# A change to a kernel

A Trainium2 kernel in raw Bass. Each change is traced through the code before it is run; then its result is given, and at the end why.

## The inputs

From the reference program:

~~~python
kernel_name = 'mk_decoder_postln_d1_seqx_r2_0c94f0'
~~~

The reference program's inputs, by name, type and shape:

~~~text
x: float32 [8, 1024, 512]
ctx_2048: float32 [8, 64, 1024]
mask_BxS2_if0: int32 [8, 64]
L0_attn_proj_mat: float32 [32, 128]
L0_attn_Wq: float32 [512, 512]
L0_attn_bq: float32 [512]
L0_attn_Wk: float32 [512, 512]
L0_attn_bk: float32 [512]
L0_attn_Wv: float32 [512, 512]
L0_attn_bv: float32 [512]
L0_attn_Wo: float32 [512, 512]
L0_attn_bo: float32 [512]
L0_xattn_W_in: float32 [512, 512]
L0_xattn_b_in: float32 [512]
L0_xattn_g_res: float32 [512]
L0_xattn_g_init: float32 [1024]
L0_ffn_weight: float32 [512, 512]
L0_ffn_bias: float32 [512]
~~~

## The kernel

This version passes the check below. Parts that the changes do not touch are left out, as marked.

~~~python
from contextlib import ExitStack
import numpy as np
import concourse.bass as bass
from concourse import mybir
from concourse.alu_op_type import AluOpType as ALU
F32 = mybir.dt.float32
F32R = mybir.dt.float32r
BF16 = mybir.dt.bfloat16
I32 = mybir.dt.int32
ACT = mybir.ActivationFunctionType
AX_X = mybir.AxisListType.X
P = 128
BATCH, SEQ, D = 8, 1024, 512
HEADS, DH, MAP = 16, 32, 128
PATCHES, DCTX = 64, 1024
KD = D // P
CHUNK = 512
TPC = CHUNK // P
CHUNKS = SEQ // CHUNK
HPG = P // DH
GROUPS = HEADS // HPG
UNIT = 1024
KPAIRS = CHUNKS * GROUPS
PAIRS_A = 2 * KPAIRS
START = 10
HALVES = 2
TPH = TPC // HALVES
ROW = D + 1
RMS_COL = D
LN_EPS = 1e-5
RMS_EPS = 1e-5
ROUND = 12582912.0
TWO_PI = float(np.nextafter(np.float32(2 * np.pi), np.float32(0)))
HALF_PI = float(np.float32(np.pi / 2))
TURNS = 1.0 / (2 * np.pi * np.sqrt(DH))
BLOCK = 32
FP6_MAX = 7.5
SCALE_MIN = 1e-30
NBLK = D // BLOCK
FP6_ROUND = 1.5 * 2.0 ** 20
EXPONENT = 0x7F800000
MAGNITUDE = 0x7FFFFFFF
NEVER = 2.0 ** 20
class Order:
    def __init__(self, steps, left, tail=None, first=None):
        self.full = {s: n for n, s in enumerate(steps)}
        self.first = {s: n for n, s in enumerate(s for s in first or steps if s not in left and s in self.full)}
        self.tail = {s: n for n, s in enumerate(s for s in tail or steps if s in left and s in self.full)}
        self.n, self.left, self.left_over = len(steps), len(self.tail), left
    def place(self, mode, step, back=0):
        if back:
            assert self.first[step] == self.full[step] - self.left
            return self.full[step] - self.left - self.n
        if mode == "first":
            return self.first[step]
        if mode == "tail":
            return self.tail[step] - self.left
        return self.full[step] - self.left
    def of(self, mode, step, by):
        return self.place(mode, step, back=by in self.left_over and step not in self.left_over)
    def at(self, i, mode, step, back=0):
        return i * self.n + self.place(mode, step, back)
    def ring(self, mode, step, depth):
        assert self.n % depth == 0 and self.left % depth == 0
        return self.place(mode, step) % depth
def wait(eng, sem, value):
    if isinstance(value, int) and value <= 0:
        return
    eng.wait_ge(sem, value)
def attention_steps():
    K = lambda c, g: ("k", c, g)
    Q = lambda c, g: ("q", c, g)
    V = lambda c, t: ("v", c, t)
    W = lambda c, t: ("wo", c, t)
# ... lines 75 to 81 left out
    after = {
        10: [sin(10), Q(1, 0), cos(10), out(9)],
        11: [sin(11), Q(1, 1), cos(11), V(0, 0), out(10)],
        12: [sin(12), Q(1, 2), cos(12), out(11), W(0, 0), W(0, 1)],
        13: [sin(13), W(0, 2), W(0, 3), cos(13), Q(1, 3), out(12)],
        14: [sin(14), K(0, 0), cos(14), stats(0), V(0, 1), V(0, 2), out(13)],
# ... lines 88 to 105 left out
    after = {
        0: [K(0, 1), sin(0), K(0, 2), cos(0), V(0, 0), V(0, 1)],
        1: [sin(1), K(0, 3), cos(1), V(0, 2), V(0, 3), V(1, 0), kv(0)],
        2: [sin(2), K(1, 0), cos(2), V(1, 1), V(1, 2), kv(1)],
    }
    first = [K(0, 0)]
# ... lines 112 to 114 left out
    after = {
        10: [wf(0), sin(10), Q(1, 0), wf(1), cos(10), out(9)],
        11: [sin(11), Q(1, 1), wf(2), cos(11), out(10)],
        12: [sin(12), Q(1, 2), cos(12), out(11), W(0, 0), W(0, 1)],
        13: [sin(13), W(0, 2), W(0, 3), cos(13), Q(1, 3), stats(0), out(12)],
        14: [sin(14), wf(3), cos(14), out(13), norm(0, 0), norm(0, 1)],
# ... lines 121 to 127 left out
def attention(nc, x, xT, WqT, bq, WkT, bk, WvT, bv, WoT, bo, proj, eye, lens, triangle, WinT, g_res, Wf,
              b_in, g_init, decay, places, ctx_in, kept, normed):
    steps, left, tail, first = attention_steps()
    assert {s for s in steps if s not in left} == set(first)
    GEMM = ("k", "q", "v", "wo", "kvt")
# ... lines 133 to 138 left out
    with ctx:
        sb = lambda name, shape, dt=F32: ctx.enter_context(nc.sbuf_tensor(name, shape, dt))
        ps = lambda name, shape: ctx.enter_context(nc.psum_tensor(name, shape, F32))
        sem = lambda name: ctx.enter_context(nc.semaphore(name))
# ... lines 143 to 179 left out
        product_done, bank_free, hi_ready = sem("product_done"), sem("bank_free"), sem("hi_ready")
# ... lines 181 to 190 left out
        bias_in, const_in, zeroed, proj_in, scaled = sem("bias_in"), sem("const_in"), sem("zeroed"), sem("proj_in"), sem("scaled")
# ... lines 192 to 217 left out
        BIASES, CONSTS = 16 * len(bias_loads), 16 * len(const_loads)
# ... lines 219 to 221 left out
        LAST = BATCH
        LN_STEPS = 8
# ... lines 224 to 227 left out
        def batch_of(i, step):
            return i - 1 if step in left else i
        def steps_of(mode):
            return {"tail": tail, "first": first, "loop": steps}[mode]
# ... lines 232 to 234 left out
            def load_xt(k):
                wait(sp, x_split, k)
                sp.dma_start(kept.xt_raw[:], xT_v[k]).then_inc(xt_loaded, 16)
            def load_x(k):
                if isinstance(k, int) and k == 0:
                    sp.wait_ge(w_split["o"], 1)
                for h in range(HALVES):
                    wait(sp, stored[h], 16 * k)
                    sp.dma_start(res[:, in_half(h), 0:D], x_v[k][:, in_half(h), :]).then_inc(x_loaded[h], 16)
            def store(k):
                for h in range(HALVES):
                    sp.wait_ge(normed_ready, HALVES * k + h + 1)
                    sp.dma_start(normed_v[k][:, in_half(h), :], res[:, in_half(h), :]).then_inc(stored[h], 16)
# ... lines 248 to 307 left out
            def add_bias(k):
                if isinstance(k, int) and k == 0:
                    pool.wait_ge(const_in, CONSTS)
                for h in range(HALVES):
                    pool.wait_ge(x_loaded[h], 16 * (k + 1))
                    for t in range(h * TPH, h * TPH + TPH):
                        last = pool.tensor_tensor(res[:, t, 0:D], res[:, t, 0:D], bo_all[:], ALU.add)
                    last.then_inc(x_biased, 1)
# ... lines 316 to 319 left out
                def step(n, instruction):
                    instruction.then_inc(ln_step, 1)
                    pool.wait_ge(ln_step, base + n)
# ... lines 323 to 332 left out
            def round_weight():
                pool.wait_ge(wf_step, 6)
                pool.tensor_tensor(wq, wf_grid[:], wround, ALU.add).then_inc(wf_moved, 1)
                pool.wait_ge(wf_moved, 1)
                pool.tensor_tensor(wq, wq, wround, ALU.subtract).then_inc(wf_moved, 1)
                pool.wait_ge(wf_moved, 2)
                pool.tensor_tensor(wf_grid[:], wq, wf_grid[:], ALU.subtract).then_inc(wf_moved, 1)
            def dequantise_weight():
                pool.wait_ge(wf_step, 8)
                pool.tensor_tensor(wq, wq, wf_grid[:], ALU.subtract).then_inc(wf_moved, 1)
                pool.wait_ge(wf_moved, 4)
                pool.tensor_tensor(in_blocks(wf_grid), in_blocks(wq), per_block(wscale), ALU.mult).then_inc(wf_moved, 1)
# ... lines 345 to 373 left out
        def _(pe):
            def product(out, left_hi, left_lo, right_hi, right_lo):
                for n in range(KD):
                    pe.matmul(out, left_hi(n), right_hi(n), start=(n == 0), stop=False)
                    pe.matmul(out, left_hi(n), right_lo(n), start=False, stop=False)
                    last = pe.matmul(out, left_lo(n), right_hi(n), start=False, stop=(n == KD - 1))
                return last
            def key_phases(hi, lo):
                for t in range(TPC):
                    tok = slice(t * P, t * P + P)
                    for n, (st, pr) in enumerate(((hi, proj_hi), (lo, proj_hi), (hi, proj_lo))):
                        for h in range(HPG):
                            rows = slice(DH * h, DH * h + DH)
                            last = pe.matmul(phases[:, h, tok], st[rows, tok], pr[rows, h % 2, :], start=(n == 0), stop=(n == 2))
                return last
            def query_phases(hi, lo):
                for n, (st, pr) in enumerate(((hi, proj_hi), (lo, proj_hi), (hi, proj_lo))):
                    for h in range(HPG):
                        rows = slice(DH * h, DH * h + DH)
                        last = pe.matmul(phases[:, h, :], pr[rows, h % 2, :], st[rows, :], start=(n == 0), stop=(n == 2))
                return last
            def batch(i, mode):
                def freed(*places):
                    wait(pe, bank_free, i * order.n + max(places) + 1)
                for s in steps_of(mode):
# ... lines 399 to 412 left out
                    if kind in ("k", "q"):
# ... lines 414 to 416 left out
                        product(b[:], lambda m: whi[kind][:, m, cols], lambda m: wlo[kind][:, m, cols],
                                lambda m: xt_hi[c][:, m, :], lambda m: xt_lo[c][:, m, :]).then_inc(product_done, 1)
                    elif kind == "v":
                        _, c, t = s
                        freed(n - 2)
                        rows = slice(t * P, t * P + P)
                        product(b[:], lambda m: xt_hi[c][:, m, rows], lambda m: xt_lo[c][:, m, rows],
                                lambda m: whi["v"][:, m, :], lambda m: wlo["v"][:, m, :]).then_inc(product_done, 1)
                    elif kind == "phase":
                        w = s[1]
# ... lines 427 to 449 left out
                    elif kind == "kvt":
                        pe.wait_ge(kv_saved, 2 * i + s[1] + 1)
                        freed(n - 2)
                        for half in range(2):
                            for g in range(2):
                                to = (2 * half + g) * P
                                last = pe.transpose(b[:, to:to + P], kv_rows[:, 2 * s[1] + g, half * MAP:half * MAP + MAP], ident[:])
                        last.then_inc(product_done, 1)
                    elif kind == "out":
                        w = s[1]
# ... lines 460 to 473 left out
                    elif kind == "wo":
# ... lines 475 to 478 left out
                        product(b[:], lambda m: att_hi[:, m, rows], lambda m: att_lo[:, m, rows],
                                lambda m: whi["o"][:, m, :], lambda m: wlo["o"][:, m, :]).then_inc(product_done, 1)
                    elif kind == "ends":
                        pe.wait_ge(lens_ready, 1)
                        pe.wait_ge(out_free, out_order.at(i, mode, ("out", PAIRS_A - 1)) + 1)
                        pe.matmul(kv_sum[0:PATCHES, 0, 0:BATCH], triangle_sb[:], lens_f[:], start=True, stop=True).then_inc(ends_summed, 1)
                    elif kind == "repeats":
                        pe.wait_ge(ends_step, 5)
                        pe.matmul(ends_rows, all_ones[:], spread.rearrange("p b q -> p (b q)"), start=True, stop=True).then_inc(ends_spread, 1)
                    elif kind == "wf" and s[1] == 5:
                        pe.wait_ge(wf_moved, 5)
# ... lines 490 to 499 left out
        def _(act):
            def batch(i, mode):
                for s in steps_of(mode):
# ... lines 503 to 532 left out
                    elif kind in ("k", "q"):
                        _, c, g = s
                        b = bank[order.ring(mode, s, 2)]
                        w = (0 if kind == "k" else KPAIRS) + c * GROUPS + g
                        act.wait_ge(product_done, order.at(i, mode, s) + 1)
                        wait(act, phase_ready, PAIRS_A * batch_of(i, s) + w - 1)
                        act.activation(stack_hi[w % 2][:], b[:], ACT.Identity, bias=bias[kind][:, g:g + 1]).then_inc(hi_ready, 1)
# ... lines 540 to 551 left out
            for to, of in bias_loads:
                act.dma_start(to, of).then_inc(bias_in, 16)
            act.wait_ge(xt_loaded, 16)
            for n in range(KD):
                last = act.activation(xt_hi[0][:, n, :], kept.xt_raw[:, n, :], ACT.Identity)
            last.then_inc(split_hi, 1)
            for to, of in const_loads:
                act.dma_start(to, of).then_inc(const_in, 16)
            act.wait_ge(bias_in, BIASES)
            batch(0, "first")
            with act.Fori(1, LAST) as i:
# ... lines 563 to 565 left out
        def _(dve):
            def split_weight(n, m):
                dve.wait_ge(w_in[m], 16)
                dve.tensor_copy(whi[m][:], stage[m]).then_inc(w_hi_done, 1)
                dve.wait_ge(w_hi_done, n + 1)
                dve.tensor_tensor(wlo[m][:], stage[m], whi[m][:].bitcast(F32), ALU.subtract).then_inc(w_split[m], 1)
            def quantise_weight(n):
                if n == 0:
                    dve.wait_ge(const_in, CONSTS)
                    dve.tensor_copy(lens_f[:], lens_i[:]).then_inc(lens_ready, 1)
                    dve.wait_ge(wf_in, 16)
                    dve.tensor_reduce(wscale[:], in_blocks(wf_grid), AX_X, ALU.max, apply_absolute_value=True).then_inc(wf_step, 1)
                    dve.wait_ge(wf_step, 1)
                    dve.tensor_scalar(wscale[:], wscale[:], 1.0 / FP6_MAX, SCALE_MIN, ALU.mult, ALU.max).then_inc(wf_step, 1)
                    dve.wait_ge(wf_step, 2)
                    dve.reciprocal(winv[:], wscale[:]).then_inc(wf_step, 1)
                elif n == 1:
                    dve.wait_ge(wf_step, 3)
                    dve.tensor_tensor(in_blocks(wf_grid), in_blocks(wf_grid), per_block(winv), ALU.mult).then_inc(wf_step, 1)
                elif n == 2:
                    dve.wait_ge(wf_step, 4)
                    dve.wait_ge(feat_used, KPAIRS * BATCH)
                    dve.tensor_scalar(wround.bitcast(I32), wf_grid[:].bitcast(I32), EXPONENT, None, ALU.bitwise_and).then_inc(wf_step, 1)
                    dve.wait_ge(wf_step, 5)
                    dve.tensor_scalar(wround, wround, 1.0, FP6_ROUND, ALU.max, ALU.mult).then_inc(wf_step, 1)
                elif n == 3:
                    dve.wait_ge(wf_moved, 3)
                    dve.scalar_tensor_tensor(wf_grid[:], wround, 2.0 ** -4 / FP6_ROUND, wf_grid[:], ALU.mult, ALU.is_equal).then_inc(wf_step, 1)
                elif n == 4:
                    dve.wait_ge(wf_step, 7)
                    dve.scalar_tensor_tensor(wf_grid[:], wround, 2.0 ** -3 / FP6_ROUND, wf_grid[:], ALU.mult, ALU.mult).then_inc(wf_step, 1)
            def batch(i, mode):
                for s in steps_of(mode):
# ... lines 599 to 607 left out
                    if kind == "phase":
                        w = s[1]
                        for p in range(2):
                            f = feat[2 * (w % 2) + p]
                            dve.wait_ge(rounded, 2 * (PAIRS_A * own + w) + p + 1)
                            dve.scalar_tensor_tensor(f[:, 0, :], f[:, 0, :], ROUND, phases[:, 2 * p:2 * p + 2, :].rearrange("p h n -> p (h n)"),
                                                     ALU.subtract, ALU.subtract).then_inc(frac_ready, 1)
                    elif kind == "sin":
                        w = s[1]
# ... lines 617 to 621 left out
                    elif kind in ("k", "q"):
# ... lines 623 to 625 left out
                        dve.scalar_tensor_tensor(stack_lo[w % 2][:], b[:], bias[kind][:, g:g + 1], stack_hi[w % 2][:].bitcast(F32),
                                                 ALU.add, ALU.subtract).then_inc(bank_free, 1)
                    elif kind == "v":
                        _, c, t = s
                        dve.wait_ge(product_done, n + 1)
                        if mode != "first":
                            dve.wait_ge(feat_used, KPAIRS * (i - 1) + GROUPS * c + GROUPS)
                        dve.tensor_tensor(v[c][:, t, :], b[:], bv_all[:], ALU.add).then_inc(bank_free, 1)
                    elif kind == "kvsave":
                        pair = slice(2 * s[1], 2 * s[1] + 2)
                        dve.wait_ge(feat_used, KPAIRS * i + GROUPS + 2 + 2 * s[1])
                        dve.tensor_scalar(kv_rows[:, pair, :], kv_sum[:, pair, :], 1.0 / MAP, None, ALU.mult).then_inc(kv_saved, 1)
                    elif kind == "kvt":
                        dve.wait_ge(product_done, n + 1)
                        dve.tensor_copy(kv_cols[:, :, 2 * s[1] * P:2 * (s[1] + 1) * P],
                                        b[:].rearrange("p (f n) -> p f n", f=2)).then_inc(bank_free, 1)
                    elif kind == "out":
# ... lines 643 to 645 left out
                        dve.tensor_tensor(att_lo[:, g, :], out_part[w % len(out_part)], att_hi[:, g, :].bitcast(F32),
                                          ALU.subtract).then_inc(out_free, 1)
                    elif kind == "wo":
                        _, c, t = s
                        k = 2 * own + c
                        dve.wait_ge(product_done, n + 1)
                        dve.wait_ge(x_biased, HALVES * k + t // TPH + 1)
                        last = dve.tensor_tensor(res[:, t, 0:D], b[:], res[:, t, 0:D], ALU.add)
# ... lines 654 to 672 left out
                    elif kind == "wf":
                        for m in range(KD):
                            dve.wait_ge(wf_hi_done, m + 1)
                            dve.tensor_tensor(wlo["v"][:, m, :], wf_bank[m], whi["v"][:, m, :].bitcast(F32), ALU.subtract).then_inc(wf_split, 1)
                    elif kind == "win":
                        for m in range(KD):
                            dve.wait_ge(win_hi_done, m + 1)
                            dve.scalar_tensor_tensor(wlo["k"][:, m, :], win_stage[:, m, :], g_res_col[:, m:m + 1],
                                                     whi["k"][:, m, :].bitcast(F32), ALU.mult, ALU.subtract).then_inc(win_split, 1)
                    elif kind == "ends":
                        dve.wait_ge(ends_summed, 1)
                        dve.tensor_scalar(ends[:], kv_sum[0:PATCHES, 0, 0:BATCH], -1.0, None, ALU.add).then_inc(ends_step, 1)
                        dve.wait_ge(ends_step, 1)
                        dve.tensor_scalar(wrapped[:], ends[:], 0.0, float(SEQ), ALU.is_lt, ALU.mult).then_inc(ends_step, 1)
                        dve.wait_ge(ends_step, 2)
                        dve.tensor_tensor(ends[:], ends[:], wrapped[:], ALU.add).then_inc(ends_step, 1)
                        dve.wait_ge(ends_step, 3)
                        dve.tensor_copy(all_ones[:], ones_row[:].to_broadcast([PATCHES, PATCHES])).then_inc(ends_step, 1)
                        dve.tensor_tensor(spread, ident[0:PATCHES, 0:PATCHES].unsqueeze(1).to_broadcast([PATCHES, BATCH, PATCHES]),
                                          ends[:].unsqueeze(2).to_broadcast([PATCHES, BATCH, PATCHES]), ALU.mult).then_inc(ends_step, 1)
                    elif kind == "repeats":
                        dve.wait_ge(ends_spread, 1)
                        dve.tensor_tensor(equal, ends_rows.rearrange("p (b q) -> p b q", b=BATCH),
                                          ends[:].unsqueeze(2).to_broadcast([PATCHES, BATCH, PATCHES]), ALU.is_equal).then_inc(ends_step, 1)
                        dve.wait_ge(ends_step, 6)
                        dve.tensor_tensor(equal, equal, triangle_sb[:].unsqueeze(1).to_broadcast([PATCHES, BATCH, PATCHES]),
                                          ALU.subtract).then_inc(ends_step, 1)
                        dve.wait_ge(ends_step, 7)
                        dve.tensor_reduce(repeats[:], equal, AX_X, ALU.max).then_inc(ends_step, 1)
# ... lines 702 to 714 left out
            dve.wait_ge(proj_in, 16 * HPG)
            dve.tensor_scalar(pstage[:], pstage[:], TURNS, None, ALU.mult).then_inc(scaled, 1)
            dve.wait_ge(scaled, 1)
            dve.tensor_copy(proj_hi[:], pstage[:]).then_inc(proj_hi_done, 1)
            dve.wait_ge(proj_hi_done, 1)
            dve.tensor_tensor(proj_lo[:], pstage[:], proj_hi[:].bitcast(F32), ALU.subtract).then_inc(proj_split, 1)
            dve.wait_ge(bias_in, BIASES)
            batch(0, "first")
            with dve.Fori(1, LAST) as i:
                batch(i, "loop")
            batch(LAST, "tail")
PAIR = 2
TILES = range(PAIR)
PAIRS = BATCH * SEQ // (PAIR * P)
PPB = SEQ // (PAIR * P)
BODY_BATCHES = 2
BODY = BODY_BATCHES * PPB
BODIES = PAIRS // BODY
LIN, SCALE, QUANT, BACK, FFN = 1, 2, 3, 3, 4
RING = BODY
# ... lines 735 to 764 left out
OF_BATCH = ("select", "count", "choose", "patch", "table")
def slot_steps(mode, s):
    lag = {"lin": LIN, "scale": SCALE, "quant": QUANT, "back": BACK, "ffn": FFN}
    batch_pair = 0 if mode == "first" and s == 0 else PPB * (s // PPB + 1)
    of = lambda what: batch_pair if what in OF_BATCH else s - lag.get(what, 0)
    steps = [(what, of(what), *tile) for what, *tile in slot_order(mode, s)]
    return [x for x in steps if mode != "last" or x[0] not in OF_BATCH or x[1] < BODY]
def context_and_quantised(nc, normed, ctx_in, bf, kept, out):
    slots = {mode: [slot_steps(mode, s) for s in range(FFN if mode == "tail" else BODY)] for mode in ("first", "loop", "last", "tail")}
    GEMM = ("lin", "turn", "ffn", "back")
    every = {mode: [x for slot in slots[mode] for x in slot] for mode in slots}
    left = {x for x in every["loop"] if x[1] < 0}
    def order_of(*kinds):
        return Order([x for x in every["loop"] if x[0] in kinds], left, every["tail"], every["first"])
    GEMM = ("lin", "turn", "ffn", "back")
    order = order_of(*GEMM)
    hi_order = order_of("turn", "back")
    ctx = ExitStack()
    with ctx:
        sb = lambda name, shape, dt=F32: ctx.enter_context(nc.sbuf_tensor(name, shape, dt))
        ps = lambda name, shape: ctx.enter_context(nc.psum_tensor(name, shape, F32))
        sem = lambda name: ctx.enter_context(nc.semaphore(name))
        win_hi, win_lo, wf_hi, wf_lo, ident, ends = kept.win_hi, kept.win_lo, kept.wf_hi, kept.wf_lo, kept.ident, kept.ends
        b_in_all, g_init_all, decay, patch_of_row = kept.kv_cols[:, 0, :], kept.kv_cols[0:PATCHES, 1, :], kept.decay, kept.patch_of_row
        bf_all = sb("bf_all", [P, D])
        places_sb = kept.kv_rows[0:PATCHES, :, :].rearrange("p g m -> p (g m)")
        ones = sb("ones", [PATCHES, P], BF16)
        minus_half = sb("minus_half", [P, 2 * PAIR])
        eps4 = sb("eps4", [P, 2 * PAIR])
        rms_eps = sb("rms_eps", [PATCHES, 1])
        sums = [sb(f"sums{r}", [P, 2 * PAIR]) for r in range(2)]
        var = sb("var", [P, 2 * PAIR])
        bank = [ps(f"bank2_{r}", [P, D]) for r in range(4)]
        counts = ps("counts", [P, SEQ])
        table_sum = ps("table_sum", [P, D])
        constants = ps("constants", [P, PAIR * NBLK + 2 * PAIR])
        least, nothing = constants[:, 0:PAIR * NBLK], constants[:, PAIR * NBLK:]
        bias_in, const_set = sem("bias_in"), sem("const_set")
        xs = [*kept.first_rows, *(sb(f"xs{r}", [P, PAIR, ROW])[:] for r in range(len(kept.first_rows), RING))]
        turn_hi = [sb(f"turn_hi{n}", [P, KD * P], F32R) for n in TILES]
        turn_lo = [sb(f"turn_lo{n}", [P, KD * P], F32R) for n in TILES]
        back_hi = [sb(f"back_hi{n}", [P, KD * P], F32R) for n in TILES]
        back_lo = [sb(f"back_lo{n}", [P, KD * P], F32R) for n in TILES]
# ... lines 808 to 816 left out
        rstd = sb("rstd", [P, 2 * PAIR])
        shift = sb("shift", [P, 2 * PAIR])
        at_end = sb("at_end", [PATCHES, SEQ], BF16)
        chosen = [sb(f"chosen{b}", [P, SEQ], F32R) for b in range(BODY_BATCHES)]
        context = kept.fold[0:PATCHES, :]
        squares = sb("squares", [PATCHES, DCTX])
        shifted_square, mean_square, ctx_inv = sb("shifted_square", [PATCHES, 1]), sb("mean_square", [PATCHES, 1]), sb("ctx_inv", [PATCHES, 1])
        patch = sb("patch", [PATCHES, D])
        table = sb("table", [P, D])
        table_parts = [sb(f"table_parts{b}", [P, D], F32R) for b in range(BODY_BATCHES)]
        x_loaded, context_in = kept.x_loaded, kept.context_in
        stored = [sem(f"stored2_{r}") for r in range(RING)]
        product_done, bank_free, hi_ready = sem("product2_done"), sem("bank2_free"), sem("hi2_ready")
        at_end_ready, square_shifted, mean_square_ready, ctx_inv_ready = sem("at_end_ready"), sem("square_shifted"), sem("mean_square_ready"), sem("ctx_inv_ready")
        patch_ready, counted = sem("patch_ready"), sem("counted")
        chosen_ready, table_done, table_read, table_hi, table_ready = sem("chosen_ready"), sem("table_done"), sem("table_read"), sem("table_hi"), sem("table_ready")
        peak_ready, scale_known, scale_ready, y_ready = sem("peak_ready"), sem("scale_known"), sem("scale_ready"), sem("y_ready")
        exponent_ready, grid_ready, rounded, q_ready, d_ready = sem("exponent_ready"), sem("grid_ready"), sem("rounded2"), sem("q_ready"), sem("d_ready")
        biased, means_ready, var_ready, shifted_ready = sem("biased2"), sem("means_ready"), sem("var_ready"), sem("shifted_ready")
        rstd_ready, shift_ready, normed2, normed3 = sem("rstd_ready"), sem("shift_ready"), sem("normed2"), sem("normed3")
        normed_v = normed.rearrange("(n l p) d -> n p l d", p=P, l=PAIR)
        out_v = out.rearrange("b (n l p) d -> (b n) p l d", p=P, l=PAIR)
        def runs(mode, step):
            return step[1] < 0 if mode == "tail" else (mode in ("loop", "last") or step[1] >= 0)
        def place(mode, step):
            if step in order.full:
                return order.place(mode, step)
            return order.place(mode, (step[0], step[1] + BODY, *step[2:]), back=1)
        def slots_of(mode):
            return enumerate(slots[mode])
        def norms_of(mode, s):
            return [(lag, first) for what, lag, first in (("lin", LIN, 0), ("ffn", FFN, PAIR)) if runs(mode, (what, s - lag))]
        STATS = {
            "first": lambda i, s: PAIR * (max(0, s + 1 - LIN) + max(0, s + 1 - FFN)),
            "loop": lambda i, s: i * (2 * PAIR * BODY) + PAIR * ((s + 1 - LIN) + (s + 1 - FFN)),
            "tail": lambda i, s: i * (2 * PAIR * BODY) + PAIR * (s + 1 - FFN),
        }
# ... lines 854 to 856 left out
        def _(sp):
            def body(i, mode):
                for s, _ in slots_of(mode):
                    if mode != "first":
                        sp.wait_ge(stored[s % RING], 16 * i)
                    if mode != "first" or s >= len(kept.first_rows):
                        sp.dma_start(xs[s % RING], normed_v[BODY * i + s]).then_inc(x_loaded[s % RING], 16)
                    if s in CONTEXT_LOADS[mode]:
                        b = BODY_BATCHES * i + s // PPB + 1
                        sp.wait_ge(patch_ready, b)
                        sp.dma_start(context, ctx_in[b]).then_inc(context_in, 16)
            CONTEXT_LOADS = {"first": (3, 5), "loop": (1, 5), "last": (1,)}
# ... lines 869 to 874 left out
        def _(pool):
            wide = lambda a: a[:].unsqueeze(2).to_broadcast([P, PAIR * NBLK, BLOCK])
            blocks = lambda a: a[:].rearrange("p (b j) -> p b j", j=BLOCK)
            def body(i, mode):
                for s, steps in slots_of(mode):
                    for step in steps:
                        kind, k = step[0], step[1]
                        pair = BODY * i + k
                        if kind == "select" and mode != "tail":
                            pool.wait_ge(mean_square_ready, BODY_BATCHES * i + k // PPB + 1)
                            pool.tensor_tensor(shifted_square[:], mean_square[:], rms_eps[:], ALU.add).then_inc(square_shifted, 1)
                            pool.wait_ge(square_shifted, BODY_BATCHES * i + k // PPB + 1)
                            pool.tensor_tensor(ctx_inv[:], shifted_square[:], minus_half[0:PATCHES, 0:1], ALU.pow).then_inc(ctx_inv_ready, 1)
                        elif kind == "scale" and runs(mode, step):
                            pool.wait_ge(scale_ready, pair + 1)
                            if mode != "first" or k >= 2:
                                pool.wait_ge(product_done, i * order.n + place(mode, ("back", k - 2, PAIR - 1)) + 1)
                            for t in TILES:
                                rows = scaled[k % 2][:, t * D:(t + 1) * D].rearrange("p (b j) -> p b j", j=BLOCK)
                                of = xs[k % RING][:, t, 0:D].rearrange("p (b j) -> p b j", j=BLOCK)
                                by = inv[:, t * NBLK:(t + 1) * NBLK].unsqueeze(2).to_broadcast([P, NBLK, BLOCK])
                                last = pool.tensor_tensor(rows, of, by, ALU.mult)
                            last.then_inc(y_ready, 1)
                        elif kind == "norms":
                            slot = BODY * i + s
                            pool.wait_ge(means_ready, 2 * (slot + 1))
                            wait(pool, var_ready, STATS[mode](i, s))
                            pool.tensor_tensor(shifted[:], var[:], eps4[:], ALU.add).then_inc(shifted_ready, 1)
                            pool.wait_ge(shifted_ready, slot + 1)
                            pool.tensor_tensor(rstd[:], shifted[:], minus_half[:], ALU.pow).then_inc(rstd_ready, 1)
                            pool.wait_ge(rstd_ready, slot + 1)
                            pool.tensor_tensor(shift[:], neg_mean[:], rstd[:], ALU.mult).then_inc(shift_ready, 1)
                        elif kind == "quant" and runs(mode, step):
                            pool.wait_ge(rounded, pair + 1)
                            pool.tensor_tensor(quantised[:], quantised[:], grid[:], ALU.subtract).then_inc(q_ready, 1)
                            pool.wait_ge(q_ready, pair + 1)
                            pool.tensor_tensor(blocks(scaled[k % 2]), blocks(quantised), wide(scale[k % 2]), ALU.mult).then_inc(d_ready, 1)
                            for t in TILES:
                                last = pool.tensor_tensor(xs[k % RING][:, t, 0:D], xs[k % RING][:, t, 0:D], bf_all[:], ALU.add)
                            last.then_inc(biased, 1)
            pool.wait_ge(bias_in, 16)
            pool.wait_ge(const_set, 1)
            body(0, "first")
            with pool.Fori(1, BODIES - 1) as i:
                body(i, "loop")
            body(BODIES - 1, "last")
            body(BODIES, "tail")
        @block.tensor
        def _(pe):
            def product(o, hi, lo, w_hi, w_lo, closed):
                for n in range(KD):
                    cols = slice(n * P, n * P + P)
                    pe.matmul(o, hi[:, cols], w_hi[:, n, :], start=(n == 0), stop=False)
                    pe.matmul(o, hi[:, cols], w_lo[:, n, :], start=False, stop=False)
                    last = pe.matmul(o, lo[:, cols], w_hi[:, n, :], start=False, stop=(closed and n == KD - 1))
                return last
            def body(i, mode):
                def freed(*places):
                    wait(pe, bank_free, i * order.n + max(places) + 1)
                for step in (x for _, steps in slots_of(mode) for x in steps if runs(mode, x)):
                    kind, k = step[0], step[1]
                    if kind in GEMM:
                        n, t = order.place(mode, step), step[2]
                        b = bank[order.ring(mode, step, len(bank))]
                        last_use = n - len(bank)
                    batch = BODY_BATCHES * i + k // PPB
                    bb = (k // PPB) % BODY_BATCHES
                    if kind == "turn":
                        pe.wait_ge(x_loaded[k % RING], 16 * (i + 1))
                        freed(last_use)
                        for m in range(KD):
                            last = pe.transpose(b[:, m * P:(m + 1) * P], xs[k % RING][:, t, m * P:(m + 1) * P], ident[:])
                        last.then_inc(product_done, 1)
                    elif kind == "lin":
                        freed(last_use, place(mode, ("turn", k, t)))
                        product(b[:], turn_hi[t], turn_lo[t], win_hi, win_lo, False)
                        if k % PPB == 0 and t == 0:
                            pe.wait_ge(chosen_ready, batch + 1)
                            pe.wait_ge(table_ready, batch + 1)
                        col = ((k % PPB) * PAIR + t) * P
                        pe.matmul(b[:], chosen[bb][:, col:col + P], table_parts[bb][:], start=False, stop=True).then_inc(product_done, 1)
                    elif kind == "count":
                        pe.wait_ge(at_end_ready, batch + 1)
                        wait(pe, chosen_ready, batch)
                        for h in range(SEQ // D):
                            last = pe.matmul(counts[:, h * D:(h + 1) * D], ones[:], at_end[:, h * D:(h + 1) * D], start=True, stop=True)
                        last.then_inc(counted, 1)
                    elif kind == "table":
                        pe.wait_ge(patch_ready, batch + 1)
                        wait(pe, table_read, batch)
                        pe.matmul(table_sum[:], decay[:], patch[:], start=True, stop=True).then_inc(table_done, 1)
                    elif kind == "back":
                        pe.wait_ge(d_ready, BODY * i + k + 1)
                        freed(last_use)
                        for m in range(KD):
                            at = t * D + m * P
                            last = pe.transpose(b[:, m * P:(m + 1) * P], scaled[k % 2][:, at:at + P], ident[:])
                        last.then_inc(product_done, 1)
                    elif kind == "ffn":
                        freed(last_use, place(mode, ("back", k, t)))
                        product(b[:], back_hi[t], back_lo[t], wf_hi, wf_lo, True).then_inc(product_done, 1)
            body(0, "first")
            with pe.Fori(1, BODIES - 1) as i:
                body(i, "loop")
            body(BODIES - 1, "last")
            body(BODIES, "tail")
        @block.scalar
        def _(act):
            def store(i, k):
                pair = BODY * i + k
                act.wait_ge(normed3, PAIR * (pair + 1))
                act.dma_start(out_v[pair], xs[k % RING][:, :, 0:D]).then_inc(stored[k % RING], 16)
            def body(i, mode):
                for s, steps in slots_of(mode):
                    if mode != "first" or s > FFN:
                        store(i, s - FFN - 1)
                    for step in steps:
                        kind, k = step[0], step[1]
                        if kind in ("turn", "back") and runs(mode, step):
                            t = step[2]
                            act.wait_ge(product_done, order.at(i, mode, step) + 1)
                            to = (turn_hi if kind == "turn" else back_hi)[t]
                            act.activation(to[:], bank[order.ring(mode, step, len(bank))][:], ACT.Identity).then_inc(hi_ready, 1)
                        elif kind == "select" and mode != "tail":
                            act.wait_ge(context_in, 16 * (BODY_BATCHES * i + k // PPB + 1))
                            act.activation(squares[:], context, ACT.Square, scale=DCTX ** -0.5, accum_out=mean_square[:]).then_inc(mean_square_ready, 1)
                        elif kind == "table" and mode != "tail":
                            batch = BODY_BATCHES * i + k // PPB
                            act.wait_ge(table_read, batch + 1)
                            act.activation(table_parts[(k // PPB) % BODY_BATCHES][:], table[:], ACT.Identity).then_inc(table_hi, 1)
                        elif kind == "norms":
                            act.wait_ge(means_ready, 2 * (BODY * i + s + 1))
                            for lag, first in norms_of(mode, s):
                                for n in range(first, first + PAIR):
                                    act.activation(centred[n][:], xs[(s - lag) % RING][:, n - first, 0:D], ACT.Square, scale=D ** -0.5,
                                                   bias=neg_part[:, n:n + 1], accum_out=var[:, n:n + 1]).then_inc(var_ready, 1)
                    act.wait_ge(shift_ready, BODY * i + s + 1)
                    for kind, lag, ready, first in (("lin", LIN, normed2, 0), ("ffn", FFN, normed3, PAIR)):
                        if not runs(mode, (kind, s - lag)):
                            continue
                        for t in TILES:
                            n = first + t
                            rows = xs[(s - lag) % RING][:, t, 0:D]
                            act.activation(rows, rows, ACT.Identity, scale=rstd[:, n:n + 1], bias=shift[:, n:n + 1]).then_inc(ready, 1)
            act.dma_start(bf_all[:], bf.rearrange("(a n) -> a n", a=1).to_broadcast([P, D])).then_inc(bias_in, 16)
            body(0, "first")
            with act.Fori(1, BODIES - 1) as i:
                body(i, "loop")
            body(BODIES - 1, "last")
            body(BODIES, "tail")
            store(BODIES, -1)
            for r in range(RING):
                act.wait_ge(stored[r], 16 * BODIES)
        @block.vector
        def _(dve):
            def body(i, mode):
                for s, steps in slots_of(mode):
                    slot = BODY * i + s
                    for step in steps:
                        kind, k = step[0], step[1]
                        pair = BODY * i + k
                        batch = BODY_BATCHES * i + k // PPB
                        bb = (k // PPB) % BODY_BATCHES
                        if kind not in ("means", "norms") and not runs(mode, step):
                            continue
                        if kind in GEMM:
                            n, t = order.at(i, mode, step), step[2]
                            b = bank[order.ring(mode, step, len(bank))]
                        if kind == "select":
                            dve.tensor_scalar(at_end[:], places_sb, ends[:, bass.ds(batch, 1)], None, ALU.is_ge).then_inc(at_end_ready, 1)
                        elif kind == "lin":
                            rows = xs[k % RING]
                            dve.wait_ge(product_done, n + 1)
                            dve.scalar_tensor_tensor(rows[:, t, 0:D], rows[:, t, 0:D], rows[:, t, RMS_COL:RMS_COL + 1], b[:],
                                                     ALU.mult, ALU.add, accum_out=sums[s % 2][:, t:t + 1]).then_inc(bank_free, 1)
                        elif kind in ("turn", "back"):
                            hi, lo = (turn_hi, turn_lo) if kind == "turn" else (back_hi, back_lo)
                            dve.wait_ge(hi_ready, hi_order.at(i, mode, step) + 1)
                            dve.tensor_tensor(lo[t][:], b[:], hi[t][:].bitcast(F32), ALU.subtract).then_inc(bank_free, 1)
                        elif kind == "patch":
                            dve.wait_ge(ctx_inv_ready, batch + 1)
                            dve.scalar_tensor_tensor(patch[:], context[:, 0:D], ctx_inv[:], g_init_all, ALU.mult, ALU.mult).then_inc(patch_ready, 1)
                        elif kind == "choose":
                            dve.wait_ge(counted, batch + 1)
                            dve.tensor_scalar(chosen[bb][:], counts[:], 1.0, patch_of_row[:, 0:1], ALU.max, ALU.is_equal).then_inc(chosen_ready, 1)
                        elif kind == "table":
                            dve.wait_ge(table_done, batch + 1)
                            dve.tensor_tensor(table[:], table_sum[:], b_in_all, ALU.add).then_inc(table_read, 1)
                            dve.wait_ge(table_hi, batch + 1)
                            low = slice(PATCHES, P)
                            dve.tensor_tensor(table_parts[bb][low, :], table[low, :], table_parts[bb][low, :].bitcast(F32), ALU.subtract).then_inc(table_ready, 1)
                        elif kind == "scale":
                            of = scale[k % 2]
                            dve.wait_ge(normed2, PAIR * (pair + 1))
                            if mode != "first" or k >= 2:
                                dve.wait_ge(d_ready, pair - 1)
                            dve.tensor_reduce(of[:], xs[k % RING][:, :, 0:D].rearrange("p l (b j) -> p l b j", j=BLOCK), AX_X, ALU.max,
                                              apply_absolute_value=True).then_inc(peak_ready, 1)
                            dve.wait_ge(peak_ready, pair + 1)
                            dve.scalar_tensor_tensor(of[:], of[:], 1.0 / FP6_MAX, least, ALU.mult, ALU.max).then_inc(scale_known, 1)
                            dve.wait_ge(scale_known, pair + 1)
                            dve.reciprocal(inv[:], of[:]).then_inc(scale_ready, 1)
                        elif kind == "ffn":
                            dve.wait_ge(product_done, n + 1)
                            dve.wait_ge(biased, pair + 1)
                            rows = xs[k % RING][:, t, 0:D]
                            dve.scalar_tensor_tensor(rows, b[:], 1.0, rows, ALU.mult, ALU.add,
                                                     accum_out=sums[s % 2][:, PAIR + t:PAIR + t + 1]).then_inc(bank_free, 1)
                        elif kind == "means":
                            for lag, _ in norms_of(mode, s)[-1:]:
                                dve.wait_ge(bank_free, order.at(i, mode, ({LIN: "lin", FFN: "ffn"}[lag], s - lag, PAIR - 1)) + 1)
                            wait(dve, shift_ready, slot)
                            dve.scalar_tensor_tensor(neg_part[:], sums[s % 2][:], -D ** -1.5, nothing, ALU.mult, ALU.add).then_inc(means_ready, 1)
                            dve.scalar_tensor_tensor(neg_mean[:], sums[s % 2][:], -1.0 / D, nothing, ALU.mult, ALU.add).then_inc(means_ready, 1)
                        elif kind == "quant":
                            y = scaled[k % 2]
                            dve.wait_ge(y_ready, pair + 1)
                            dve.tensor_scalar(grid[:].bitcast(I32), y[:].bitcast(I32), EXPONENT, None, ALU.bitwise_and).then_inc(exponent_ready, 1)
                            dve.wait_ge(exponent_ready, pair + 1)
                            dve.tensor_scalar(grid[:], grid[:], 1.0, FP6_ROUND, ALU.max, ALU.mult).then_inc(grid_ready, 1)
                            dve.wait_ge(grid_ready, pair + 1)
                            dve.tensor_tensor(quantised[:], y[:], grid[:], ALU.add).then_inc(rounded, 1)
            dve.memset(ones[:], 1.0)
            dve.memset(minus_half[:], -0.5)
            dve.memset(eps4[:], LN_EPS)
            dve.memset(nothing, 0.0)
            dve.memset(least, SCALE_MIN)
            for a in (*sums, var):
                dve.memset(a[:], 1.0)
            dve.memset(rms_eps[:], RMS_EPS).then_inc(const_set, 1)
            body(0, "first")
            with dve.Fori(1, BODIES - 1) as i:
                body(i, "loop")
            body(BODIES - 1, "last")
            body(BODIES, "tail")
def _layout(inputs):
    a = {k: np.asarray(v) for k, v in inputs.items()}
    c = np.ascontiguousarray
    x = a["x"].reshape(BATCH * SEQ, D)
    col = lambda v: c(v.reshape(KD, P).T)
    dt = -np.log(-np.expm1(np.float32(-1e-3)))
    back = np.arange(PATCHES)[None, :] - np.arange(PATCHES)[:, None]
# ... lines 1117 to 1127 left out
class Kept:
    def __init__(self, nc, ctx):
        sb = lambda name, shape, dt=F32: ctx.enter_context(nc.sbuf_tensor(name, shape, dt))
        self.win_hi, self.win_lo = sb("win_hi", [P, KD, D], F32R), sb("win_lo", [P, KD, D], F32R)
        self.wf_hi, self.wf_lo = sb("wf_hi", [P, KD, D], F32R), sb("wf_lo", [P, KD, D], F32R)
# ... lines 1133 to 1137 left out
        self.x_loaded = [ctx.enter_context(nc.semaphore(f"x2_loaded{r}")) for r in range(RING)]
        self.context_in = ctx.enter_context(nc.semaphore("context_in"))
        self.decay = sb("decay_sb", [PATCHES, P])
        self.patch_of_row = sb("patch_of_row", [P, 1])
        self.stored = ctx.enter_context(nc.semaphore("stored"))
# ... lines 1143 to 1145 left out
def program(nc, t, out):
    normed = nc.dram_tensor("normed", (BATCH * SEQ, ROW), F32, kind="Internal").ap()
    with ExitStack() as ctx:
        kept = Kept(nc, ctx)
        attention(nc, t["x"], t["xT"], t["WqT"], t["bq"], t["WkT"], t["bk"], t["WvT"], t["bv"], t["WoT"], t["bo"],
                  t["proj"], t["eye"], t["lens"], t["triangle"], t["WinT"], t["g_res"], t["Wf"],
                  t["b_in"], t["g_init"], t["decay"], t["places"], t["ctx"], kept, normed)
        context_and_quantised(nc, normed, t["ctx"], t["bf"], kept, out)
def kernel(**inputs):
    import concourse.bacc as bacc
    from concourse.bass_utils import run_bass_kernel_spmd
    nc = bacc.Bacc("TRN2", target_bir_lowering=False, num_devices=1)
    arrays = _layout(inputs)
    tensors = {n: nc.dram_tensor(n, a.shape, mybir.dt.from_np(a.dtype), kind="ExternalInput").ap() for n, a in arrays.items()}
    out = nc.dram_tensor("out", (BATCH, SEQ, D), F32, kind="ExternalOutput").ap()
    program(nc, tensors, out)
    return run_bass_kernel_spmd(nc, [arrays], core_ids=[0]).results[0]["out"]
~~~

## The check

Each version is built for the chip and then run in the instruction-level simulator with its race detector on. The run must end, and the outputs must be finite and agree with the reference within bounds. A version can fail by a data race, a semaphore race, a deadlock, NaN or inf, wrong values, a read of memory that it has not written, or a refusal by the build. The simulator fills memory that was never written with NaN and refuses most reads of bytes that still belong to an earlier tile.

## Change 1, to the kernel above

~~~diff
--- before.py
+++ after.py
@@ -786,7 +786,8 @@
         sem = lambda name: ctx.enter_context(nc.semaphore(name))
         win_hi, win_lo, wf_hi, wf_lo, ident, ends = kept.win_hi, kept.win_lo, kept.wf_hi, kept.wf_lo, kept.ident, kept.ends
         b_in_all, g_init_all, decay, patch_of_row = kept.kv_cols[:, 0, :], kept.kv_cols[0:PATCHES, 1, :], kept.decay, kept.patch_of_row
-        bf_all = sb("bf_all", [P, D])
+        bf_rows, bf_high, low_row = sb("bf_rows", [2, D]), sb("bf_high", [2, D], F32R), sb("low_row", [2, 1])
+        bf_parts, minus_rows = sb("bf_parts", [P, D], F32R), sb("minus_rows", [P, P], F32R)
         places_sb = kept.kv_rows[0:PATCHES, :, :].rearrange("p g m -> p (g m)")
         ones = sb("ones", [PATCHES, P], BF16)
         minus_half = sb("minus_half", [P, 2 * PAIR])
@@ -832,7 +833,7 @@
         chosen_ready, table_done, table_read, table_hi, table_ready = sem("chosen_ready"), sem("table_done"), sem("table_read"), sem("table_hi"), sem("table_ready")
         peak_ready, scale_known, scale_ready, y_ready = sem("peak_ready"), sem("scale_known"), sem("scale_ready"), sem("y_ready")
         exponent_ready, grid_ready, rounded, q_ready, d_ready = sem("exponent_ready"), sem("grid_ready"), sem("rounded2"), sem("q_ready"), sem("d_ready")
-        biased, means_ready, var_ready, shifted_ready = sem("biased2"), sem("means_ready"), sem("var_ready"), sem("shifted_ready")
+        bias_split, means_ready, var_ready, shifted_ready = sem("bias_split"), sem("means_ready"), sem("var_ready"), sem("shifted_ready")
         rstd_ready, shift_ready, normed2, normed3 = sem("rstd_ready"), sem("shift_ready"), sem("normed2"), sem("normed3")
         normed_v = normed.rearrange("(n l p) d -> n p l d", p=P, l=PAIR)
         out_v = out.rearrange("b (n l p) d -> (b n) p l d", p=P, l=PAIR)
@@ -909,10 +910,6 @@
                             pool.tensor_tensor(quantised[:], quantised[:], grid[:], ALU.subtract).then_inc(q_ready, 1)
                             pool.wait_ge(q_ready, pair + 1)
                             pool.tensor_tensor(blocks(scaled[k % 2]), blocks(quantised), wide(scale[k % 2]), ALU.mult).then_inc(d_ready, 1)
-                            for t in TILES:
-                                last = pool.tensor_tensor(xs[k % RING][:, t, 0:D], xs[k % RING][:, t, 0:D], bf_all[:], ALU.add)
-                            last.then_inc(biased, 1)
-            pool.wait_ge(bias_in, 16)
             pool.wait_ge(const_set, 1)
             body(0, "first")
             with pool.Fori(1, BODIES - 1) as i:
@@ -972,7 +969,10 @@
                         last.then_inc(product_done, 1)
                     elif kind == "ffn":
                         freed(last_use, place(mode, ("back", k, t)))
-                        product(b[:], back_hi[t], back_lo[t], wf_hi, wf_lo, True).then_inc(product_done, 1)
+                        product(b[:], back_hi[t], back_lo[t], wf_hi, wf_lo, False)
+                        if mode == "first" and k == 0 and t == 0:
+                            pe.wait_ge(bias_split, 2)
+                        pe.matmul(b[:], minus_rows[:], bf_parts[:], start=False, stop=True).then_inc(product_done, 1)
             body(0, "first")
             with pe.Fori(1, BODIES - 1) as i:
                 body(i, "loop")
@@ -1016,7 +1016,7 @@
                             n = first + t
                             rows = xs[(s - lag) % RING][:, t, 0:D]
                             act.activation(rows, rows, ACT.Identity, scale=rstd[:, n:n + 1], bias=shift[:, n:n + 1]).then_inc(ready, 1)
-            act.dma_start(bf_all[:], bf.rearrange("(a n) -> a n", a=1).to_broadcast([P, D])).then_inc(bias_in, 16)
+            act.dma_start(bf_rows[:], bf.rearrange("(a n) -> a n", a=1).to_broadcast([2, D])).then_inc(bias_in, 16)
             body(0, "first")
             with act.Fori(1, BODIES - 1) as i:
                 body(i, "loop")
@@ -1030,6 +1030,11 @@
             def body(i, mode):
                 for s, steps in slots_of(mode):
                     slot = BODY * i + s
+                    if mode == "first" and s == 1:
+                        dve.wait_ge(bias_in, 16)
+                        dve.tensor_copy(bf_high[:], bf_rows[:]).then_inc(bias_split, 1)
+                        dve.wait_ge(bias_split, 1)
+                        dve.scalar_tensor_tensor(bf_parts[0:2, :], bf_high[:].bitcast(F32), low_row[:, 0:1], bf_rows[:], ALU.mult, ALU.subtract).then_inc(bias_split, 1)
                     for step in steps:
                         kind, k = step[0], step[1]
                         pair = BODY * i + k
@@ -1076,7 +1081,7 @@
                             dve.reciprocal(inv[:], of[:]).then_inc(scale_ready, 1)
                         elif kind == "ffn":
                             dve.wait_ge(product_done, n + 1)
-                            dve.wait_ge(biased, pair + 1)
+                            dve.wait_ge(y_ready, pair + 1)
                             rows = xs[k % RING][:, t, 0:D]
                             dve.scalar_tensor_tensor(rows, b[:], 1.0, rows, ALU.mult, ALU.add,
                                                      accum_out=sums[s % 2][:, PAIR + t:PAIR + t + 1]).then_inc(bank_free, 1)
@@ -1095,6 +1100,11 @@
                             dve.wait_ge(grid_ready, pair + 1)
                             dve.tensor_tensor(quantised[:], y[:], grid[:], ALU.add).then_inc(rounded, 1)
             dve.memset(ones[:], 1.0)
+            dve.memset(low_row[:], 1.0)
+            dve.memset(low_row[0:1, :], 0.0)
+            dve.memset(bf_parts[:].bitcast(F32), 0.0)
+            dve.memset(minus_rows[:].bitcast(F32), 0.0)
+            dve.memset(minus_rows[0:2, :].bitcast(F32), -1.0)
             dve.memset(minus_half[:], -0.5)
             dve.memset(eps4[:], LN_EPS)
             dve.memset(nothing, 0.0)
~~~

### Trace

1. The diff, hunk by hunk.
 - Allocation: `bf_all` [P, D] goes. `bf_rows` [2, D], `bf_high` [2, D] F32R, `low_row` [2, 1], `bf_parts` [P, D] F32R and `minus_rows` [P, P] F32R come.
 - Semaphores: `biased` goes, `bias_split` comes.
 - Pool: the two adds of `bf_all` into `xs`, their increment and the `bias_in` wait go.
 - PE `ffn`: the product is left open, a one-time wait on `bias_split` is added, and one more matmul closes the group.
 - ACT: the bias DMA now fills `bf_rows`, two partitions.
 - DVE slot 1 of "first": a split of `bf_rows` into `bf_high` and `bf_parts[0:2]`.
 - DVE `ffn`: the wait on `biased` becomes one on `y_ready`.
 - DVE preamble: five memsets on `low_row`, `bf_parts` and `minus_rows`.

2. Arithmetic of the new term. `low_row` is 1 in both rows, then row 0 becomes 0. The split computes `bf_high * low_row - bf_rows`. Row 0 gives 0·hi − bf = −bf, rounded on the F32R write to −hi. Row 1 gives hi − bf = −lo. Rows 2 to 127 of `bf_parts` are 0 from the memset. `minus_rows` is −1 in rows 0 and 1 and 0 elsewhere. The matmul contracts over 128 partitions: (−1)(−hi) + (−1)(−lo) = hi + lo for every output row, which is the bias to split precision. The sign and the broadcast over rows are right.

3. The downstream sum. Before, `rows = b + (xs + bf)`; now `rows = (b + bf) + xs`. The `accum_out` sum sees the same total. Does any other reader rely on `xs` holding the bias? `scale` reads `xs` before `ffn` in both versions, and the peak reduction needs the value without the bias. `norms` for FFN reads `xs` after the DVE has written the full sum. Values agree.

4. Accumulation group. `product(..., False)` sets start at n = 0 and leaves stop unset; the new matmul has `start=False, stop=True` on the same `b[:]`. The Trainium skill's PSUM page says a matmul without `first_mm` adds where the written bit is set; the product's first matmul set the bits over all 512 columns, and no other PE instruction comes between. [P, D] fp32 is 2 KiB, one bank. `product_done` moves to the last matmul, once per step, so `order` counts are unchanged.

5. Who writes the operands before PE reads them? `minus_rows` and `bf_parts` come from DVE memsets, then `bf_parts[0:2]` from the split with the second `bias_split` increment. PE runs `pe.wait_ge(bias_split, 2)` before its first added matmul, in `ffn` k = 0, t = 0, in slot 4. The later increments sit behind the memsets in the strict FIFO of VectorE. Later `ffn` steps follow on the PE queue and the operands are never rewritten. All 128 partitions are written, so no NaN enters the contraction. In "loop" there is no new wait, and none is needed.

6. DVE split. `dve.wait_ge(bias_in, 16)` covers the only DMA on `bias_in`. `tensor_copy` raises `bias_split` to 1, and the DVE waits for 1 before reading `bf_high`. That wait also stands between the memsets and the read of `low_row`, and between the memset of `bf_parts` and its partial overwrite. Each value of `bias_split` is met by one ordered increment, so no semaphore ambiguity appears.

7. Back-to-back memsets: `low_row[:]` then `low_row[0:1, :]`, and `minus_rows[:]` then `minus_rows[0:2, :]`. Could the earlier write land last? These are two writes by one FIFO engine, both starting at partition 0, with no read between. The VectorE page records stale reads after writes on the same engine; it states that the next op does not normally start until the pipe empties and describes no reversed writes. With memsets in order, row 0 is 0 and rows 0 and 1 are −1. How the detector judges an overlap of two writes is not stated, so a small doubt stays.

8. Deadlock. The split added to DVE slot 1 waits for no other engine's work but the ACT DMA, issued before ACT's body. PE waits for `bias_split` in slot 4; the DVE reaches slot 1 with slot 0's chain, which does not involve `ffn`. Pool no longer waits for `bias_in` and still waits for `const_set`. No cycle.

9. The swapped wait. DVE `ffn` overwrites `xs[k % 8]`. Which other engine still reads it? Pool's `scale` reads both tiles and its last multiply increments `y_ready`. For pair 0 the DVE waits for 1, for pair 7 for 8, and in the loop for 8i + k + 1. Each core works through its own queue, so completion of the second tile on all cores covers the first. ACT's `normed2` write was waited on by DVE `scale`. PE's transposes of `xs` precede `lin`. The old Pool read-modify-write of `xs` is gone, so nothing else is left on those rows.

10. What else did `biased` order? It came straight after `d_ready` on Pool, with only the bias adds between. PE `back` waits for `d_ready`, then `product_done`, ACT `hi_ready`, and DVE `back(k)`, all before DVE `ffn(k)`. So the reads of `quantised`, `grid` and `scale[k % 2]` are still ordered before DVE's later writes. At k = 0, `back` is in slot 3 and `quant(1)` in slot 4, after DVE has passed `d_ready` 1. The reuse of `inv` keeps its coverage through `y_ready`, for which DVE `quant` waits ahead of the next `scale`. ACT's store waits for `normed3`, which is behind `ffn`, so SP's reload of the ring is unaffected.

11. Legality. Memsets go through `.bitcast(F32)` on F32R tiles; 0 and −1 are exact in any rounding. If the builder insists that every F32R operand be produced by an F32R write, `minus_rows` would offend; the Trainium skill does not say, and the printed kernel shows no F32R tile filled that way. The split's operands all start at partition 0 and [2, 1] is a proper per-partition scalar. The matmul has F32R on both sides with 512 moving columns.

12. Space and address. Per partition 2048 bytes go and 2048 + 2048 + 4 + 2048 + 512 = 6660 come, a growth near 4.6 KB; the total cannot be formed because allocations at 808 to 816 and in `Kept` are left out. Every later tensor of the second phase shifts. Whether an attention store still reads reused bytes depends on left-out waits (`kept.stored`, 869 to 874). The preamble was already writing second-phase tensors before.

13. Weighing. No certain fault was found. The riskiest access is DVE's overwrite of `xs` in `ffn`, closed by `dve.wait_ge(y_ready, pair + 1)`; the new operands are closed by `pe.wait_ge(bias_split, 2)`. The remaining doubts are the F32 memset of F32R operands, a builder matter, and the shifted addresses. The forecast is a pass.

Verdict before the run: it passes the check (chance of passing: 73 in 100).

### Result

The version failed with a data race.

~~~text
RaceCondition: Single-core race (core 0)
WRITE(low_row) without proper synchronization with prior op WRITE(low_row) which is DVE instruction #1120, but this WRITE is only synchronized with DVE instructions through #1118.
Prior Instruction I-8193 : DVE Memset out=[dt.float32@low_row_set:[[1, 2], [1, 1]]] mode=Const constant=1065353216 
Current Instruction I-8194 : DVE Memset out=[dt.float32@low_row_set:[[1, 1], [1, 1]]] mode=Const constant=0 
~~~

## Trying a fix

Step 7 looked at this pair but left it as a small doubt. The message gives #1120 to the prior write, I-8193, which puts 1.0 (bits 1065353216) into both rows of `low_row`. The current write, I-8194, puts 0 into row 0 and is synchronised only through #1118. The change added both memsets with no increment or wait between them, and queue order is not accepted as completion. The two memsets of `minus_rows` overlap in the same way. A repair has to make both full writes complete before either partial one. One increment on the last full memset and one wait cover both pairs. Using `bias_split` for it moves the split's wait to 2 and PE's to 3.

~~~diff
--- before.py
+++ after.py
@@ -972,5 +972,5 @@
                         product(b[:], back_hi[t], back_lo[t], wf_hi, wf_lo, False)
                         if mode == "first" and k == 0 and t == 0:
-                            pe.wait_ge(bias_split, 2)
+                            pe.wait_ge(bias_split, 3)
                         pe.matmul(b[:], minus_rows[:], bf_parts[:], start=False, stop=True).then_inc(product_done, 1)
             body(0, "first")
@@ -1034,5 +1034,5 @@
                         dve.wait_ge(bias_in, 16)
                         dve.tensor_copy(bf_high[:], bf_rows[:]).then_inc(bias_split, 1)
-                        dve.wait_ge(bias_split, 1)
+                        dve.wait_ge(bias_split, 2)
                         dve.scalar_tensor_tensor(bf_parts[0:2, :], bf_high[:].bitcast(F32), low_row[:, 0:1], bf_rows[:], ALU.mult, ALU.subtract).then_inc(bias_split, 1)
                     for step in steps:
@@ -1102,7 +1102,8 @@
             dve.memset(ones[:], 1.0)
             dve.memset(low_row[:], 1.0)
+            dve.memset(bf_parts[:].bitcast(F32), 0.0)
+            dve.memset(minus_rows[:].bitcast(F32), 0.0).then_inc(bias_split, 1)
+            dve.wait_ge(bias_split, 1)
             dve.memset(low_row[0:1, :], 0.0)
-            dve.memset(bf_parts[:].bitcast(F32), 0.0)
-            dve.memset(minus_rows[:].bitcast(F32), 0.0)
             dve.memset(minus_rows[0:2, :].bitcast(F32), -1.0)
             dve.memset(minus_half[:], -0.5)
~~~

The wait for 1 follows all three full memsets, so both partial writes are ordered. The copy then raises `bias_split` to 2 and the split to 3, which the two changed waits match. All increments come from DVE, in order, and no space is added. The first race stopped the run early, so a fault in the shifted addresses or the new matmul could still show, but none is visible in the printed lines. Chance of passing: 85 in 100.

The patched version passed the check.

The run confirms that one increment and one wait order both overlapping pairs for the checker, and that the check finds no second fault behind the race; the patched version was not run on a chip. The patch cures the fault and keeps the whole change. It gives up the back-to-back issue of the preamble memsets at that wait. No run tested the `minus_rows` pair alone. The try asks for more than is needed where it says that both full writes must complete before either partial one: each partial write needs only the full write of its own tile to be complete. The printed code shows no further place to mend.

## Why change 1 failed

The rule that decides comes from the message: program order on VectorE does not count as synchronisation, even for a write after a write. A later VectorE write to the same bytes needs an explicit drain or a wait on a completion increment raised at or after the earlier one.

Before the change these tiles did not exist, and the preamble memsets wrote disjoint bytes.

Whether a chip would be harmed is unclear. The Trainium skill's VectorE page measures stale same-engine reads after writes and says that an op which is not held starts earlier.

The trace in hindsight. Step 7 found the pair and let it go: "These are two writes by one FIFO engine, both starting at partition 0, with no read between." It leaned on queue order for overlapping writes, and cited the stale reads and the drain, but not the page's words that the drain is no data-visibility fence and that an op which is not held starts earlier. Step 13 then dropped even the "small doubt" from its list.

The printed code pointed the other way. In the passing kernel dependent VectorE steps are separated by an increment and a wait, as in `.then_inc(scaled, 1)` and `dve.wait_ge(scaled, 1)`, and its preamble memsets write disjoint bytes; `nothing` and `least` are different columns of `constants`.

Step 5's use of "the strict FIFO of VectorE" for PE's reads is not the fault. In the passing kernel the one increment `.then_inc(const_set, 1)`, on the last memset, covers the earlier memsets of `minus_half` and `eps4` that Pool reads after its wait. The patched version uses the same coverage: its increment on the full memset of `minus_rows` also covers the one of `low_row`.

Step 13's doubt about F32 memsets into F32R tiles is settled for the build, and its doubt about the shifted addresses for the check: the patched version keeps both and passes.

To carry over. When an added preamble fills a whole tile and then overwrites part of it on the same VectorE queue, look for a completion increment at or after the first write and a wait on it before the second, or for an explicit drain between the two; the checker treats overlapping writes with neither as a race.
